# A change to a kernel

A Trainium2 kernel in raw Bass. Each change is traced through the code before it is run; then its result is given, and at the end why.

## The inputs

From the reference program:

~~~python
kernel_name = 'mk_metaformer_d4_conv_nhwc768_r4_90e6b5'
~~~

The reference program's inputs, by name, type and shape:

~~~text
x: float32 [1, 16, 16, 192]
L0_conv_wq: float32 [12, 16, 192]
L0_conv_bq: float32 [12, 16]
L0_conv_wk: float32 [12, 16, 192]
L0_conv_bk: float32 [12, 16]
L0_conv_wv: float32 [12, 16, 192]
L0_conv_bv: float32 [12, 16]
L0_conv_rel_pos_h: float32 [31, 16]
L0_conv_rel_pos_w: float32 [31, 16]
L0_conv_proj_w: float32 [192, 192]
L0_conv_proj_b: float32 [192]
L0_ffn_Wg: float32 [192, 8]
L0_ffn_W1: float32 [8, 192, 768]
L0_ffn_b1: float32 [8, 768]
L0_ffn_W2: float32 [8, 768, 192]
L0_ffn_b2: float32 [8, 192]
L1_conv_qkv_w: float32 [192, 576]
L1_conv_qkv_b: float32 [576]
L1_conv_proj_w: float32 [192, 192]
L1_conv_proj_b: float32 [192]
L1_conv_rel_pos_h: float32 [63, 16]
L1_conv_rel_pos_w: float32 [63, 16]
L1_ffn_Wr: float32 [192, 8]
L1_ffn_br: float32 [8]
L1_ffn_Wfc: float32 [8, 192, 768]
L1_ffn_bfc: float32 [8, 768]
L1_ffn_Wproj: float32 [8, 768, 192]
L1_ffn_bproj: float32 [8, 192]
L2_conv_qkv_w: float32 [192, 576]
L2_conv_qkv_b: float32 [576]
L2_conv_proj_w: float32 [192, 192]
L2_conv_proj_b: float32 [192]
L2_conv_rel_pos_h: float32 [63, 16]
L2_conv_rel_pos_w: float32 [63, 16]
L2_ffn_ln1_w: float32 [192]
L2_ffn_ln2_w: float32 [192]
L2_ffn_c_attn_w: float32 [576, 192]
L2_ffn_c_proj_w: float32 [192, 192]
L2_ffn_w_g: float32 [8, 192]
L2_ffn_c_fc: float32 [8, 192, 768]
L2_ffn_c_proj_e: float32 [8, 768, 192]
L3_conv_gate_w: float32 [8, 192]
L3_conv_w1: float32 [8, 768, 192]
L3_conv_b1: float32 [8, 768]
L3_conv_w2: float32 [8, 192, 768]
L3_conv_b2: float32 [8, 192]
L3_conv_ws1: float32 [768, 192]
L3_conv_bs1: float32 [768]
L3_conv_ws2: float32 [192, 768]
L3_conv_bs2: float32 [192]
L3_ffn_Wg_s: float32 [1, 192, 384]
L3_ffn_Wu_s: float32 [1, 192, 384]
L3_ffn_Wd_s: float32 [1, 384, 192]
L3_ffn_Wg_r: float32 [8, 192, 384]
L3_ffn_Wu_r: float32 [8, 192, 384]
L3_ffn_Wd_r: float32 [8, 384, 192]
L3_ffn_W_router: float32 [192, 8]
L3_ffn_expert_bias: float32 [8]
~~~

## The kernel

This version passes the check below. Parts that the changes do not touch are left out, as marked.

~~~python
from contextlib import ExitStack
import concourse.bass as bass
from concourse import mybir
F32 = mybir.dt.float32
U32 = mybir.dt.uint32
ALU = mybir.AluOpType
ACT = mybir.ActivationFunctionType
AX = mybir.AxisListType
P = 128
SIDE = 16
T = SIDE * SIDE
TT = T // P
C = 192
KC = 2
CH = C // KC
NH = 12
HD = C // NH
SLOT = 64
PAIRS = NH // 2
GROUPS = NH // 4
REL = 2 * SIDE - 1
RELS = 2 * REL
RELW = RELS * NH
RELH = RELW // KC
E = 8
HB = 3
CAP = 64
NEG = -3.0e38
CONST = {}
_at = 0
for _name, _n in (("ident", P), ("earlier", P), ("ones", P), ("iota", E), ("onehot", TT * 2 * SIDE), ("rowhot", TT * SIDE),
                  ("causal", TT * T)):
    CONST[_name] = slice(_at, _at + _n)
    _at += _n
CONST_W = _at
ATTN = (dict(rel=True, eps=1e-6), dict(rel=True, eps=1e-6), dict(rel=True, eps=1e-6), dict(rel=False, eps=1e-5))
MOE = (
    dict(n=8, act="relu", b=True, rbias=False, over_all=True, cap=False, eps=1e-5),
    dict(n=8, act="gelu_tanh", b=True, rbias=True, over_all=False, cap=False, eps=1e-5),
    dict(n=8, act="gelu", b=False, rbias=False, over_all=False, cap=True, eps=1e-5),
    dict(n=9, act="gelu", b=True, rbias=False, over_all=False, cap=False, eps=1e-6),
    dict(n=9, act="glu", b=False, rbias=True, over_all=False, cap=False, eps=1e-5),
)
BASE = [sum(m["n"] for m in MOE[:i]) for i in range(len(MOE) + 1)]
FUNC = {"relu": ACT.Relu, "gelu_tanh": ACT.Gelu_apprx_tanh, "gelu": ACT.Gelu, "glu": ACT.Silu}
BLOCKS = (("attn", 0), ("moe", 0), ("attn", 1), ("moe", 1), ("attn", 2), ("attn", 3), ("moe", 2), ("moe", 3), ("moe", 4))
def metaformer_kernel(nc, a, out):
    ctx = ExitStack()
    with ctx:
        def sb(name, shape, dt=F32):
            return ctx.enter_context(nc.sbuf_tensor(name, shape, dt))
        def sem(name):
            return ctx.enter_context(nc.semaphore(name))
# ... lines 54 to 61 left out
        xn = sb("xn", [P, TT, C])
        xT = sb("xT", [CH, KC, T])
        consts = sb("consts", [P, CONST_W])
        ident = consts[:, CONST["ident"]]
# ... lines 66 to 80 left out
        smask = sb("smask", [P, 2, TT, 2, T])
        nmax = sb("nmax", [P, 2, TT, 2])
        rsum = sb("rsum", [P, 2, TT, 2])
        rinv = sb("rinv", [P, 2, TT, 2])
        probs = sb("probs", [P, 2, TT, 2, T])
        pT = sb("pT", [P, 2, TT, 2, T])
        oT = sb("oT", [P, GROUPS, T])
        w1 = [sb(f"w1_{s}", [CH, KC * 768]) for s in range(2)]
        w2 = [sb(f"w2_{s}", [P, 2 * HB * C]) for s in range(2)]
        wr = sb("wr", [CH, 5, KC, E])
        rbias = sb("rbias", [P, 2, TT, E])
        b1 = sb("b1", [P, 3, 9 * 2 * HB])
        b2 = sb("b2", [9, 3, C])
        lnw = sb("lnw", [CH, 2, KC])
        hid = sb("hid", [P, 2 * HB, T])
# ... lines 96 to 101 left out
        expl = sb("expl", [P, TT, E])
        first = sb("first", [P, TT, E])
        sel = sb("sel", [P, TT, E])
        chosen = sb("chosen", [P, TT, E])
        den = sb("den", [P, TT])
        rden = sb("rden", [P, TT])
        valid = sb("valid", [P, TT, E])
        gates = sb("gates", [P, TT, E + 1])
        gT = sb("gT", [E + 1, T])
        scratch = nc.dram_tensor("rel_scratch", [3, T, RELW], F32, kind="Internal").ap()
        bank = [ctx.enter_context(nc.psum_tensor(f"bank{i}", [P, 512], F32)) for i in range(8)]
        B_QT0, B_QK, B_REL, B_V = 0, (1, 2), (3, 4, 5, 6), 7
        B_KT, B_QT = (0, 1, 2), (3, 4, 5)
        B_S, B_PT, B_O, B_PROJ = ((6, 7), (0, 1)), (2, 3), (4, 5, 4), 2
        B_H, B_Y, B_R, B_B2, B_LN = (0, 1, 2), (3, 4), 5, 6, 7
        x_in, c_in = sem("x_in"), sem("consts_in")
        aw_in = [sem(f"attn_weights_in{i}") for i in range(4)]
        mw_in = [sem(f"moe_small_in{i}") for i in range(5)]
        slot_in = [sem(f"expert_weights_in{s}") for s in range(2)]
        rel_out = [sem(f"rel_to_dram{t}") for t in range(TT)]
        rel_in = [sem(f"rel_from_dram{t}") for t in range(TT)]
        y_out = sem("result_out")
        dve_own, pool_own = sem("dve_own"), sem("pool_own")
        pool_ready = sem("pool_constants_ready")
        kst_ready = sem("k_onehots_ready")
# ... lines 127 to 139 left out
        proj_psum = sem("proj_psum")
        r_psum, negm_ready, expl_ready = sem("router_psum"), sem("neg_logit_max_ready"), sem("exp_logits_ready")
        sel_ready, pos_psum, gates_ready = sem("selection_ready"), sem("positions_psum"), sem("gates_ready")
        gT_psum, gT_ready, b2_psum = sem("gatesT_psum"), sem("gatesT_ready"), sem("b2_psum")
        h_psum, h_ready = sem("hidden_psum"), sem("hidden_ready")
        silu_ready, glu_ready = sem("silu_ready"), sem("glu_ready")
        y_psum, acc_done = sem("expert_out_psum"), sem("expert_out_added")
        def rel_ap(i, t, along):
            step_h, step_w = SIDE * RELW, RELW
            if along == 0:
                first_at, step_h = t * (SIDE // TT) * NH, step_h + NH
            else:
                first_at, step_w = REL * NH, step_w + NH
            return bass.AP(scratch.tensor, i * T * RELW + t * P * RELW + first_at,
                           [[step_h, SIDE // TT], [step_w, SIDE], [1, SIDE * NH]])
        def rel_keys_ap(kh):
            return bass.AP(scratch.tensor, kh * (RELW - NH) + (REL + SIDE - 1) * NH,
                           [[NH, SIDE], [SIDE * RELW, SIDE], [1, NH]])
        def rel_loads(n):
            return 16 * (1 + SIDE // TT) + 32 * n
        block = ctx.enter_context(nc.Block())
        @block.sync
        def _(sp):
            def load_expert(m, j, i):
                g = BASE[m] + i
                s = g % 2
                e = 2 * j + i
                if m or not isinstance(j, int) or j:
                    sp.wait_ge(y_psum, 2 * (2 * j + g - 1))
                n2 = a[f"M{m}_w2"].shape[2]
                sp.dma_start(w1[s][:, :], a[f"M{m}_w1"][bass.ds(e, 1)].rearrange("a p n -> (a p) n"))\
                    .then_inc(slot_in[s], 16)
                sp.dma_start(w2[s][:, 0:n2], a[f"M{m}_w2"][bass.ds(e, 1)].rearrange("a p n -> (a p) n"))\
                    .then_inc(slot_in[s], 16)
            def load_attn(i):
                sp.dma_start(wqkv[:, i], a[f"A{i}_wqkv"]).then_inc(aw_in[i], 16)
                sp.dma_start(wproj[:, i], a[f"A{i}_wproj"]).then_inc(aw_in[i], 16)
                if ATTN[i]["rel"]:
                    sp.dma_start(bq_col[:, i], a[f"A{i}_bq"]).then_inc(aw_in[i], 16)
                    sp.dma_start(reltab[:, i], a[f"A{i}_reltab"]).then_inc(aw_in[i], 16)
                    sp.dma_start(bqkv[:, i], a[f"A{i}_bqkv"].partition_broadcast(P)).then_inc(aw_in[i], 16)
                    sp.dma_start(bproj[:, i], a[f"A{i}_bproj"].partition_broadcast(P)).then_inc(aw_in[i], 16)
            def load_small(m):
                sp.dma_start(wr[:, m], a[f"M{m}_wr"]).then_inc(mw_in[m], 16)
                if MOE[m]["rbias"]:
                    for t in range(TT):
                        sp.dma_start(rbias[:, m // 4, t], a[f"M{m}_rbias"].partition_broadcast(P)).then_inc(mw_in[m], 16)
                if MOE[m]["b"]:
                    n = MOE[m]["n"]
                    k = (0, 1, None, 2)[m]
                    sp.dma_start(b1[:, k, 0:n * 2 * HB], a[f"M{m}_b1"]).then_inc(mw_in[m], 16)
                    sp.dma_start(b2[0:n, k], a[f"M{m}_b2"]).then_inc(mw_in[m], 16)
            sp.dma_start(x[:, :, :], a["x"].rearrange("(t p) c -> p t c", p=P)).then_inc(x_in, 16)
            sp.dma_start(consts[:, :], a["consts"]).then_inc(c_in, 16)
            load_attn(0)
            load_small(0)
            nrel = 0
            for kind, n in BLOCKS:
                if kind == "attn":
                    if n < 3:
                        for i in range(2):
                            load_expert(n, 0, i)
                        if n < 2:
                            load_attn(n + 1)
                            load_small(n + 1)
                        else:
                            load_attn(3)
                            for m in (2, 3, 4):
                                load_small(m)
                            sp.dma_start(lnw[:, :, :], a["lnw"]).then_inc(mw_in[2], 16)
                    if ATTN[n]["rel"]:
                        for t in range(TT):
                            sp.wait_ge(rel_dve, TT * n + t + 1)
                            sp.wait_ge(rel_act, TT * n + t + 1)
                            sp.dma_start(scratch[n, t * P:(t + 1) * P, :], relall[:, t].rearrange("p r n -> p (r n)"))\
                                .then_inc(rel_out[t], 16)
                        for t in range(TT):
                            sp.wait_ge(rel_out[t], 16 * (n + 1))
                            if n == 0 and t == 0:
                                sp.wait_ge(rel_out[1], 16)
                            for along in range(1 if n == 0 else 2):
                                sp.dma_start(rel[:, t, along].rearrange("p r n -> p (r n)"), rel_ap(n, t, along))\
                                    .then_inc(rel_in[t], 16)
                            for k in range(SIDE // TT if n == 0 else 0):
                                sp.dma_start(rel[k * SIDE:(k + 1) * SIDE, t, 1], rel_keys_ap(t * (SIDE // TT) + k))\
                                    .then_inc(rel_in[t], 16)
                else:
                    if n > 2:
                        for i in range(2):
                            load_expert(n, 0, i)
                    with sp.Fori(1, E // 2) as j:
                        for i in range(2):
                            load_expert(n, j, i)
                    if MOE[n]["n"] > E:
                        load_expert(n, E // 2, 0)
            sp.wait_ge(acc_done, 2 * BASE[-1])
            sp.dma_start(out.rearrange("(t p) c -> p t c", p=P), x[:, :, :]).then_inc(y_out, 16)
            sp.wait_ge(y_out, 16)
        @block.gpsimd
        def _(pool):
            own = [0]
            def then(ins):
                own[0] += 1
                ins.then_inc(pool_own, 1)
            def ln(n):
                pool.wait_ge(var_ready, n + 1)
                pool.tensor_tensor(rstd[:, :], var_eps[:, :], minus_half[:, :], ALU.pow).then_inc(rstd_ready, 1)
            pool.memset(minus_half[:, :], -0.5).then_inc(pool_own, 1)
            pool.wait_ge(pool_own, 1)
            ln(0)
            pool.memset(q_st[:, :, :, :], 0.0).then_inc(pool_ready, 1)
            pool.memset(k_st[:, :, :, :], 0.0).then_inc(pool_ready, 1)
            pool.memset(v_st[:, :, :, :], 0.0).then_inc(pool_ready, 1)
            pool.memset(kT[:, :, :, :], 0.0).then_inc(pool_ready, 1)
            pool.memset(gates[:, :, E:E + 1], 1.0).then_inc(pool_ready, 1)
            pool.wait_ge(c_in, 16)
            pool.wait_ge(pool_ready, 2)
            for t in range(TT):
                at = CONST["onehot"].start + t * 2 * SIDE
                oh = consts[:, at:at + SIDE].unsqueeze(1).broadcast_to([P, NH, SIDE])
                pool.tensor_copy(k_st[:, t, :, HD:HD + SIDE], oh).then_inc(kst_ready, 1)
                at = CONST["rowhot"].start + t * SIDE
                oh = consts[:, at:at + SIDE].unsqueeze(1).broadcast_to([P, NH, SIDE])
                pool.tensor_copy(q_st[:, t, :, HD + SIDE:HD + 2 * SIDE], oh).then_inc(kst_ready, 1)
            def attn(n):
                if n == 1:
                    pool.wait_ge(kT_psum, 3)
                    for t in range(TT):
                        at = CONST["onehot"].start + t * 2 * SIDE + SIDE
                        oh = consts[:, at:at + SIDE].unsqueeze(1).broadcast_to([P, NH, SIDE])
                        pool.tensor_copy(k_st[:, t, :, HD + SIDE:HD + 2 * SIDE], oh).then_inc(kst_ready, 1)
                if ATTN[n]["rel"]:
                    for t in range(TT):
                        pool.wait_ge(rel_in[t], rel_loads(n))
                        for along in range(2):
                            side = k_st if n == 0 and along else q_st
# ... lines 276 to 278 left out
                else:
                    pool.wait_ge(qT_psum, 3 * n)
                    pool.memset(q_st[:, :, :, HD:HD + 2 * SIDE], 0.0).then_inc(q_rel_ready, 1)
                for p in range(PAIRS):
                    g = n * PAIRS + p
                    pool.wait_ge(rinv_ready, g + 1)
                    for t in range(TT):
                        pr = probs[:, p % 2, t]
# ... lines 287 to 295 left out
                        ln(nln)
                        nln += 1
                    attn(n)
                else:
                    ln(nln)
                    nln += 1
        @block.scalar
        def _(act):
            def x_transposed(k, weight):
                act.wait_ge(xT_psum, k + 1)
                if weight is None:
                    act.activation(xT[:, :, :].rearrange("p k t -> p (k t)"), bank[B_LN][0:CH, :], ACT.Copy).then_inc(xT_ready, 1)
                else:
                    act.wait_ge(mw_in[2], 32)
                    act.activation(xT[:, 0], bank[B_LN][0:CH, 0:T], ACT.Copy, scale=lnw[:, weight, 0:1])
                    act.activation(xT[:, 1], bank[B_LN][0:CH, T:2 * T], ACT.Copy, scale=lnw[:, weight, 1:2]).then_inc(xT_ready, 1)
            def attn(n):
                if ATTN[n]["rel"]:
                    for t in range(TT):
                        act.wait_ge(rel_psum, 4 * n + 2 * t + 2)
                        act.activation(relall[:, t, :, NH // 2:NH],
                                       bank[B_REL[2 * t + 1]][:, 0:RELH].rearrange("p (r n) -> p r n", n=NH // 2),
                                       ACT.Copy).then_inc(rel_act, 1)
                if n == 0:
                    act.wait_ge(pool_ready, 4)
                for b in range(3):
                    act.wait_ge(kT_psum, 3 * n + b + 1)
                    act.activation(kT[0:SLOT, 2 * b:2 * b + 2, 0, :],
                                   bank[B_KT[b]][0:SLOT, :].rearrange("p (a t) -> p a t", a=2), ACT.Copy).then_inc(kT_act, 1)
                for b in (0, 2):
                    act.wait_ge(qT_psum, 3 * n + b + 1)
                    act.activation(qT[:, 2 * b:2 * b + 2, :].rearrange("p a t -> p (a t)"), bank[B_QT[b]][:, :], ACT.Copy).then_inc(qT_act, 1)
                def exps(p):
                    for t in range(TT):
                        act.wait_ge(nmax_ready, 2 * (n * PAIRS + p) + t + 1)
                        for h in range(2):
                            src = smask[:, p % 2, t, h] if n == 3 else bank[B_S[p % 2][t]][:, h * T:(h + 1) * T]
                            act.activation(probs[:, p % 2, t, h], src, ACT.Exp, bias=nmax[:, p % 2, t, h:h + 1],
                                           accum_out=rsum[:, p % 2, t, h:h + 1]).then_inc(exp_ready, 1)
                exps(0)
                exps(1)
                for p in range(PAIRS):
                    act.wait_ge(pT_psum, n * PAIRS + p + 1)
                    act.activation(pT[:, p % 2, 0].rearrange("p h t -> p (h t)"), bank[B_PT[0]][:, :], ACT.Copy).then_inc(pT_act, 1)
                    if p + 2 < PAIRS:
                        exps(p + 2)
                    if p % 2:
                        g = p // 2
                        act.wait_ge(o_psum, n * PAIRS + p + 1)
                        act.activation(oT[:, g, :], bank[B_O[g]][:, 0:T], ACT.Copy).then_inc(o_ready, 1)
            def moe(m):
                cfg = MOE[m]
                act.wait_ge(negm_ready, m + 1)
                for t in range(TT):
                    act.activation(expl[:, t, :], logits[:, t, :], ACT.Exp, bias=nmax_l[:, t:t + 1]).then_inc(expl_ready, 1)
                if cfg["b"]:
                    act.wait_ge(mw_in[m], {0: 48, 1: 80, 3: 48}[m])
                def expert(j, i):
                    g = BASE[m] + i
                    for b in range(HB):
                        act.wait_ge(h_psum, 3 * (2 * j + g) + b + 1)
                        if cfg["act"] == "glu":
                            act.activation(silu_g[:, b, :], bank[B_H[b]][:, 0:T], ACT.Silu).then_inc(silu_ready, 1)
                        elif not cfg["b"]:
                            act.activation(hid[:, 2 * b:2 * b + 2, :].rearrange("p c t -> p (c t)"), bank[B_H[b]][:, :],
                                           FUNC[cfg["act"]]).then_inc(h_ready, 1)
                        else:
                            k = (0, 1, None, 2)[m]
                            for c in range(2):
                                at = (2 * j + i) * 2 * HB + 2 * b + c
                                ins = act.activation(hid[:, 2 * b + c, :], bank[B_H[b]][:, c * T:(c + 1) * T],
                                                     FUNC[cfg["act"]], bias=b1[:, k, bass.ds(at, 1)])
                            ins.then_inc(h_ready, 1)
                for i in range(2):
                    expert(0, i)
                    if cfg["b"] and i == 0:
                        k = (0, 1, None, 2)[m]
                        act.wait_ge(gT_psum, (k + 1))
                        act.activation(gT[0:cfg["n"], :], bank[B_R][0:cfg["n"], T:2 * T], ACT.Copy).then_inc(gT_ready, 1)
                with act.Fori(1, E // 2) as j:
                    for i in range(2):
                        expert(j, i)
                if cfg["n"] > E:
                    expert(E // 2, 0)
# ... lines 380 to 385 left out
        def _(pe):
            def x_transposed(k, n):
                if k == 0:
                    pe.wait_ge(c_in, 16)
                for t in range(TT):
                    pe.wait_ge(xn_ready, 2 * n + t + 1)
                    for c in range(KC):
                        ins = pe.transpose(bank[B_LN][0:CH, c * T + t * P:c * T + (t + 1) * P],
                                           xn[:, t, c * CH:(c + 1) * CH], ident)
                ins.then_inc(xT_psum, 1)
            def attn(n, k):
                pe.wait_ge(aw_in[n], 96 if ATTN[n]["rel"] else 32)
                pe.wait_ge(xT_ready, k + 1)
                if ATTN[n]["rel"]:
# ... lines 400 to 441 left out
                def scores(p):
# ... lines 443 to 452 left out
                    for t in range(TT):
                        pe.matmul(bank[B_S[p % 2][t]][:, :], qT[:, p, t * P:(t + 1) * P],
                                  kT[:, p].rearrange("p h t -> p (h t)"), start=True, stop=True).then_inc(s_psum, 1)
                scores(0)
                scores(1)
# ... lines 458 to 483 left out
                    pe.wait_ge(o_ready, GROUPS * n + g + 1)
                for t in range(TT):
                    for g in range(GROUPS):
                        ins = pe.matmul(bank[B_PROJ][:, t * C:(t + 1) * C], oT[:, g, t * P:(t + 1) * P], wproj[:, n, g, :],
                                        start=(g == 0), stop=(g == GROUPS - 1))
                ins.then_inc(proj_psum, 1)
            def moe(m, k):
                cfg = MOE[m]
                pe.wait_ge(mw_in[m], {0: 48, 1: 80, 2: 32, 3: 48, 4: 48}[m])
                pe.wait_ge(xT_ready, k + 1)
                for t in range(TT):
                    for c in range(KC):
                        ins = pe.matmul(bank[B_R][:, t * E:(t + 1) * E], xT[:, c, t * P:(t + 1) * P], wr[:, m, c, :],
                                        start=(c == 0), stop=(c == KC - 1))
                ins.then_inc(r_psum, 1)
                def expert(j, i):
                    g = BASE[m] + i
                    s = g % 2
                    glu = cfg["act"] == "glu"
                    pe.wait_ge(slot_in[s], 32 * (j + g // 2 + 1))
                    for b in range(HB):
                        for c2 in range(2):
                            at = (2 * b + c2) * P
                            for c in range(KC):
                                ins = pe.matmul(bank[B_H[b]][:, c2 * T:(c2 + 1) * T], w1[s][:, c * 768 + at:c * 768 + at + P],
                                                xT[:, c, :], start=(c == 0), stop=(c == KC - 1))
                        ins.then_inc(h_psum, 1)
                    pe.wait_ge(acc_done, 2 * (2 * j + g))
                    nc2 = HB if glu else 2 * HB
                    for t in range(TT):
                        for c in range(nc2):
                            if t == 0 and glu:
                                pe.wait_ge(glu_ready, 3 * (2 * j + g - BASE[4]) + c + 1)
                            if t == 0 and not glu and c % 2 == 0:
                                pe.wait_ge(h_ready, 3 * (2 * j + g) + c // 2 + 1)
                            ins = pe.matmul(bank[B_Y[t]][:, 0:C], hid[:, c, t * P:(t + 1) * P], w2[s][:, c * C:(c + 1) * C],
                                            start=(c == 0), stop=(c == nc2 - 1))
                        ins.then_inc(y_psum, 1)
                for i in range(2):
                    expert(0, i)
                    if i == 0 and cfg["cap"]:
                        pe.wait_ge(sel_ready, 1)
                        earlier, ones = consts[:, CONST["earlier"]], consts[:, CONST["ones"]]
                        pe.matmul(bank[B_R][:, 64:64 + E], earlier, sel[:, 0, :], start=True, stop=True)
                        pe.matmul(bank[B_R][:, 64 + E:64 + 2 * E], ones, sel[:, 0, :], start=True, stop=False)
                        pe.matmul(bank[B_R][:, 64 + E:64 + 2 * E], earlier, sel[:, 1, :], start=False, stop=True)\
                            .then_inc(pos_psum, 1)
                    if cfg["b"]:
                        kb = (0, 1, None, 2)[m]
                        n = cfg["n"]
                        if i == 0:
                            pe.wait_ge(gates_ready, m + 1)
                            for t in range(TT):
                                ins = pe.transpose(bank[B_R][0:n, T + t * P:T + (t + 1) * P], gates[:, t, 0:n], ident)
                            ins.then_inc(gT_psum, 1)
                        else:
                            pe.wait_ge(gT_ready, kb + 1)
                            for t in range(TT):
                                ins = pe.matmul(bank[B_B2][:, t * C:(t + 1) * C], gT[0:n, t * P:(t + 1) * P], b2[0:n, kb, :],
                                                start=True, stop=True)
                            ins.then_inc(b2_psum, 1)
                with pe.Fori(1, E // 2) as j:
                    for i in range(2):
                        expert(j, i)
                if cfg["n"] > E:
                    expert(E // 2, 0)
# ... lines 550 to 557 left out
        def _(dve):
            own = [0]
            def then(ins):
                own[0] += 1
                ins.then_inc(dve_own, 1)
            def settle():
                dve.wait_ge(dve_own, own[0])
            def ln(n, src, eps, dst=xn):
                for t in range(TT):
                    then(dve.bn_stats(stats[:, t, :], src[:, t, :]))
                settle()
                for t in range(TT):
                    then(dve.bn_aggr(moments[:, t, :], stats[:, t, :]))
                settle()
                dve.tensor_scalar(var_eps[:, :], moments[:, :, 1], eps, None, ALU.add).then_inc(var_ready, 1)
                dve.wait_ge(rstd_ready, n + 1)
                for t in range(TT):
                    dve.tensor_scalar(dst[:, t, :], src[:, t, :], moments[:, t, 0:1], rstd[:, t:t + 1],
                                      ALU.subtract, ALU.mult).then_inc(xn_ready, 1)
            def attn(n):
# ... lines 578 to 625 left out
                def row_max(p):
                    for t in range(TT):
                        dve.wait_ge(s_psum, 2 * (n * PAIRS + p) + t + 1)
                        s = bank[B_S[p % 2][t]][:, :].rearrange("p (h k) -> p h k", h=2)
                        if n == 3:
                            at = CONST["causal"].start + t * T
                            mask = consts[:, at:at + T].unsqueeze(1).broadcast_to([P, 2, T])
                            then(dve.tensor_tensor(smask[:, p % 2, t], s, mask, ALU.add))
                            settle()
                            s = smask[:, p % 2, t]
                        dve.tensor_reduce(nmax[:, p % 2, t, :], s, AX.X, ALU.max, negate=True).then_inc(nmax_ready, 1)
                def recip(p):
                    dve.wait_ge(exp_ready, 4 * (n * PAIRS + p + 1))
                    dve.reciprocal(rinv[:, p % 2].rearrange("p t h -> p (t h)"), rsum[:, p % 2].rearrange("p t h -> p (t h)"))\
                        .then_inc(rinv_ready, 1)
# ... lines 641 to 643 left out
                for p in range(PAIRS):
                    if p + 1 < PAIRS:
                        recip(p + 1)
                    dve.wait_ge(pT_psum, n * PAIRS + p + 1)
                    dve.tensor_copy(pT[:, p % 2, 1].rearrange("p h t -> p (h t)"), bank[B_PT[1]][:, :]).then_inc(pT_dve, 1)
                    if p + 2 < PAIRS:
                        row_max(p + 2)
# ... lines 651 to 656 left out
            def moe(m):
# ... lines 658 to 669 left out
                settle()
                dve.tensor_scalar(nmax_l[:, :], top8[:, :, 0], -1.0, None, ALU.mult).then_inc(negm_ready, 1)
                for t in range(TT):
                    then(dve.max_index(top_i[:, t, :], top8[:, t, :], logits[:, t, :]))
# ... lines 674 to 679 left out
                for t in range(TT):
                    ins = dve.scalar_tensor_tensor(sel[:, t, :], iota, top_f[:, t, 1:2], first[:, t, :], ALU.is_equal, ALU.add)
                    if cfg["cap"] and t:
                        ins.then_inc(sel_ready, 1)
                    else:
                        then(ins)
                settle()
                if cfg["cap"]:
                    dve.wait_ge(sel_ready, 1)
                dve.wait_ge(expl_ready, 2 * (m + 1))
                then(dve.tensor_tensor(chosen[:, :, :], expl[:, :, :], sel[:, :, :], ALU.mult))
                settle()
                then(dve.tensor_reduce(den[:, :], (expl if cfg["over_all"] else chosen)[:, :, :], AX.X, ALU.add))
                settle()
                then(dve.reciprocal(rden[:, :], den[:, :]))
                settle()
                if cfg["cap"]:
                    dve.wait_ge(pos_psum, 1)
                    then(dve.tensor_scalar(valid[:, :, :], bank[B_R][:, 64:64 + TT * E].rearrange("p (t e) -> p t e", t=TT),
                                           float(CAP), None, ALU.is_lt))
                    settle()
                    then(dve.tensor_tensor(chosen[:, :, :], chosen[:, :, :], valid[:, :, :], ALU.mult))
                    settle()
                for t in range(TT):
                    ins = dve.tensor_scalar(gates[:, t, 0:E], chosen[:, t, :], rden[:, t:t + 1], None, ALU.mult)
                    if t == 0:
                        then(ins)
                ins.then_inc(gates_ready, 1)
                settle()
                dve.wait_ge(gates_ready, m + 1)
                def expert(j, i):
                    g = BASE[m] + i
                    if cfg["act"] == "glu":
                        for b in range(HB):
                            dve.wait_ge(silu_ready, 3 * (2 * j + i) + b + 1)
                            dve.tensor_tensor(hid[:, b, :], silu_g[:, b, :], bank[B_H[b]][:, T:2 * T], ALU.mult)\
                                .then_inc(glu_ready, 1)
                    for t in range(TT):
                        dve.wait_ge(y_psum, 2 * (2 * j + g) + t + 1)
                        dve.scalar_tensor_tensor(x[:, t, :], bank[B_Y[t]][:, 0:C], gates[:, t, bass.ds(2 * j + i, 1)],
                                                 x[:, t, :], ALU.mult, ALU.add).then_inc(acc_done, 1)
                if m == 2:
                    then(dve.tensor_tensor(x[:, :, :], x[:, :, :], tln[:, :, :], ALU.add))
                    settle()
                for i in range(2):
                    expert(0, i)
                if cfg["b"]:
                    k = (0, 1, None, 2)[m]
                    dve.wait_ge(b2_psum, k + 1)
                    dve.wait_ge(acc_done, 2 * (BASE[m] + 2))
                    then(dve.tensor_tensor(x[:, :, :], bank[B_B2][:, 0:TT * C].rearrange("p (t c) -> p t c", t=TT), x[:, :, :], ALU.add))
                    settle()
# ... lines 732 to 734 left out
                if cfg["n"] > E:
                    expert(E // 2, 0)
                dve.wait_ge(acc_done, 2 * BASE[m + 1])
            dve.wait_ge(x_in, 16)
            nln = 0
# ... lines 740 to 751 left out
def _layout(i):
    import numpy as np
    def rows(w):
        return np.ascontiguousarray(w.reshape(KC, CH, -1).transpose(1, 0, 2))
    def heads_padded(w):
        p = np.zeros((GROUPS, 4, 32, w.shape[1]), w.dtype)
        p[:, :, :HD] = w.reshape(GROUPS, 4, HD, -1)
        return np.ascontiguousarray(p.reshape(GROUPS, P, -1).transpose(1, 0, 2))
    def rel_table(th, tw, n):
        t = np.zeros((NH // KC, HD, RELS, NH // KC), th.dtype)
        tw = tw[:REL]
        both = np.concatenate([th[:REL], tw if n else tw[::-1]], 0).T
        for h in range(NH // KC):
            t[h, :, :, h] = both
        return np.ascontiguousarray(t.reshape(CH, RELH))
    def up(w):
        return np.ascontiguousarray(w.reshape(w.shape[0], KC, CH, -1).transpose(0, 2, 1, 3).reshape(w.shape[0], CH, -1))
    def down(w):
        n = w.shape[0]
        return np.ascontiguousarray(w.reshape(n, -1, P, C).transpose(0, 2, 1, 3).reshape(n, P, -1))
    def cols(b):
        return np.ascontiguousarray(b.reshape(b.shape[0], -1, P).transpose(2, 0, 1).reshape(P, -1))
# ... lines 774 to 786 left out
    w1 = [i["L0_ffn_W1"], i["L1_ffn_Wfc"], i["L2_ffn_c_fc"],
          np.concatenate([i["L3_conv_w1"], i["L3_conv_ws1"][None]], 0).transpose(0, 2, 1)]
    w2 = [i["L0_ffn_W2"], i["L1_ffn_Wproj"], i["L2_ffn_c_proj_e"],
          np.concatenate([i["L3_conv_w2"], i["L3_conv_ws2"][None]], 0).transpose(0, 2, 1)]
# ... lines 791 to 801 left out
    a["lnw"] = np.ascontiguousarray(np.stack([i["L2_ffn_ln1_w"], i["L2_ffn_ln2_w"]], 0).reshape(2, KC, CH).transpose(2, 0, 1))
    c = np.zeros((P, CONST_W), np.float32)
    c[:, CONST["ident"]] = np.eye(P)
    c[:, CONST["earlier"]] = np.triu(np.ones((P, P)), 1)
    c[:, CONST["ones"]] = 1.0
    c[:, CONST["iota"]] = np.arange(E)
    tok = np.arange(T)
    hot = np.zeros((T, 2, SIDE), np.float32)
    hot[tok, 0, SIDE - 1 - tok // SIDE] = 1.0
    hot[tok, 1, SIDE - 1 - tok % SIDE] = 1.0
    c[:, CONST["onehot"]] = hot.reshape(TT, P, 2 * SIDE).transpose(1, 0, 2).reshape(P, -1)
    row = (tok[:, None] // SIDE == np.arange(SIDE)).astype(np.float32)
    c[:, CONST["rowhot"]] = row.reshape(TT, P, SIDE).transpose(1, 0, 2).reshape(P, -1)
# ... lines 815 to 818 left out
def kernel(**inputs):
# ... lines 820 to 825 left out
    for name, v in _layout({k: _np.asarray(v) for k, v in inputs.items()}).items():
        v = _np.ascontiguousarray(v)
        arrays[f"in_{name}_dram"] = v
        args[name] = nc.dram_tensor(f"in_{name}_dram", v.shape, _mybir.dt.from_np(v.dtype), kind="ExternalInput").ap()
    out = nc.dram_tensor("out_dram", (T, C), F32, kind="ExternalOutput").ap()
# ... lines 831 to 834 left out
~~~

## The check

Each version is built for the chip and then run in the instruction-level simulator with its race detector on. The run must end, and the outputs must be finite and agree with the reference within bounds. A version can fail by a data race, a semaphore race, a deadlock, NaN or inf, wrong values, a read of memory that it has not written, or a refusal by the build. The simulator fills memory that was never written with NaN and refuses most reads of bytes that still belong to an earlier tile.

## Change 1, to the kernel above

~~~diff
--- before.py
+++ after.py
@@ -28,7 +28,7 @@
 NEG = -3.0e38
 CONST = {}
 _at = 0
-for _name, _n in (("ident", P), ("earlier", P), ("ones", P), ("iota", E), ("onehot", TT * 2 * SIDE), ("rowhot", TT * SIDE),
+for _name, _n in (("ident", P), ("earlier", P), ("ones", P), ("iota", E), ("onehot", TT * 2 * SIDE), ("rowhot", TT * SIDE), ("places", 64),
                   ("causal", TT * T)):
     CONST[_name] = slice(_at, _at + _n)
     _at += _n
@@ -41,7 +41,10 @@
     dict(n=9, act="gelu", b=True, rbias=False, over_all=False, cap=False, eps=1e-6),
     dict(n=9, act="glu", b=False, rbias=True, over_all=False, cap=False, eps=1e-5),
 )
-BASE = [sum(m["n"] for m in MOE[:i]) for i in range(len(MOE) + 1)]
+BASE = [sum(m["n"] for m in MOE[:i] if not m["cap"]) for i in range(len(MOE) + 1)]
+EP = E // 2
+SHIFT = (0, 0, 0, 0, 1)
+USED = ((0, 0), (4, 4), (8, 8), (10, 10), (15, 14))
 FUNC = {"relu": ACT.Relu, "gelu_tanh": ACT.Gelu_apprx_tanh, "gelu": ACT.Gelu, "glu": ACT.Silu}
 BLOCKS = (("attn", 0), ("moe", 0), ("attn", 1), ("moe", 1), ("attn", 2), ("attn", 3), ("moe", 2), ("moe", 3), ("moe", 4))
 def metaformer_kernel(nc, a, out):
@@ -85,8 +88,8 @@
         probs = sb("probs", [P, 2, TT, 2, T])
         pT = sb("pT", [P, 2, TT, 2, T])
         oT = sb("oT", [P, GROUPS, T])
-        w1 = [sb(f"w1_{s}", [CH, KC * 768]) for s in range(2)]
-        w2 = [sb(f"w2_{s}", [P, 2 * HB * C]) for s in range(2)]
+        w1 = [sb(f"w1_{s}", [CH, KC * 768]) for s in range(4)]
+        w2 = [sb(f"w2_{s}", [P, 2 * HB * C]) for s in range(4)]
         wr = sb("wr", [CH, 5, KC, E])
         rbias = sb("rbias", [P, 2, TT, E])
         b1 = sb("b1", [P, 3, 9 * 2 * HB])
@@ -105,19 +108,27 @@
         chosen = sb("chosen", [P, TT, E])
         den = sb("den", [P, TT])
         rden = sb("rden", [P, TT])
-        valid = sb("valid", [P, TT, E])
+        place = sb("place", [P, TT, E])
         gates = sb("gates", [P, TT, E + 1])
         gT = sb("gT", [E + 1, T])
+        disp = probs[:, 0].rearrange("p t h k -> p t (h k)")
+        comb = probs[:, 1].rearrange("p t h k -> p t (h k)")
+        combT = pT[:, 0].rearrange("p t h k -> p (t h) k")
+        xdT = pT[0:CH, 1].rearrange("p t h k -> p t (h k)")
+        hplace = smask[:, 0].rearrange("p t h k -> p (t h k)")[:, 0:768]
+        hplaceT = hid[:, 0:HB, :].rearrange("p c t -> p (c t)")
+        yplace = smask[:, 1].rearrange("p t h k -> p (t h k)")[:, 0:C]
         scratch = nc.dram_tensor("rel_scratch", [3, T, RELW], F32, kind="Internal").ap()
         bank = [ctx.enter_context(nc.psum_tensor(f"bank{i}", [P, 512], F32)) for i in range(8)]
         B_QT0, B_QK, B_REL, B_V = 0, (1, 2), (3, 4, 5, 6), 7
         B_KT, B_QT = (0, 1, 2), (3, 4, 5)
         B_S, B_PT, B_O, B_PROJ = ((6, 7), (0, 1)), (2, 3), (4, 5, 4), 2
         B_H, B_Y, B_R, B_B2, B_LN = (0, 1, 2), (3, 4), 5, 6, 7
+        B_XD, B_HP, B_HT, B_YP, B_SUM = (0, 1), ((0, 1), (2, 3)), (5, 6), 7, 4
         x_in, c_in = sem("x_in"), sem("consts_in")
         aw_in = [sem(f"attn_weights_in{i}") for i in range(4)]
         mw_in = [sem(f"moe_small_in{i}") for i in range(5)]
-        slot_in = [sem(f"expert_weights_in{s}") for s in range(2)]
+        slot_in = [sem(f"expert_weights_in{s}") for s in range(4)]
         rel_out = [sem(f"rel_to_dram{t}") for t in range(TT)]
         rel_in = [sem(f"rel_from_dram{t}") for t in range(TT)]
         y_out = sem("result_out")
@@ -143,6 +154,12 @@
         gT_psum, gT_ready, b2_psum = sem("gatesT_psum"), sem("gatesT_ready"), sem("b2_psum")
         h_psum, h_ready = sem("hidden_psum"), sem("hidden_ready")
         silu_ready, glu_ready = sem("silu_ready"), sem("glu_ready")
+        disp_ready, comb_ready = sem("dispatch_ready"), sem("combine_ready")
+        xd_psum, xd_act, xd_dve = sem("dispatched_psum"), sem("dispatched_act"), sem("dispatched_dve")
+        combT_psum, combT_act, combT_dve = sem("combT_psum"), sem("combT_act"), sem("combT_dve")
+        hp_psum, hp_ready = sem("pair_hidden_psum"), sem("pair_hidden_ready")
+        hpT_psum, hpT_act, hpT_dve = sem("pair_hiddenT_psum"), sem("pair_hiddenT_act"), sem("pair_hiddenT_dve")
+        yp_psum, yp_ready, sum_psum = sem("pair_out_psum"), sem("pair_out_ready"), sem("sum_psum")
         y_psum, acc_done = sem("expert_out_psum"), sem("expert_out_added")
         def rel_ap(i, t, along):
             step_h, step_w = SIDE * RELW, RELW
@@ -161,11 +178,19 @@
         @block.sync
         def _(sp):
             def load_expert(m, j, i):
-                g = BASE[m] + i
-                s = g % 2
                 e = 2 * j + i
-                if m or not isinstance(j, int) or j:
-                    sp.wait_ge(y_psum, 2 * (2 * j + g - 1))
+                s = (i + SHIFT[m]) % 2
+                first = isinstance(j, int) and j == 0
+                if m == 2:
+                    s = e % 4
+                    if e < 2:
+                        sp.wait_ge(y_psum, 2 * (BASE[m] + i - 1))
+                    elif e >= 4:
+                        sp.wait_ge(yp_psum, e // 2 - 1)
+                elif m == 3 and first:
+                    sp.wait_ge(yp_psum, 3)
+                elif m or not first:
+                    sp.wait_ge(y_psum, 2 * (2 * j + BASE[m] + i - 1))
                 n2 = a[f"M{m}_w2"].shape[2]
                 sp.dma_start(w1[s][:, :], a[f"M{m}_w1"][bass.ds(e, 1)].rearrange("a p n -> (a p) n"))\
                     .then_inc(slot_in[s], 16)
@@ -197,6 +222,9 @@
             for kind, n in BLOCKS:
                 if kind == "attn":
                     if n < 3:
+                        if n == 2:
+                            load_expert(2, 1, 0)
+                            load_expert(2, 1, 1)
                         for i in range(2):
                             load_expert(n, 0, i)
                         if n < 2:
@@ -227,6 +255,10 @@
                     if n > 2:
                         for i in range(2):
                             load_expert(n, 0, i)
+                    if n == 2:
+                        for e in range(4, E):
+                            load_expert(n, e // 2, e % 2)
+                        continue
                     with sp.Fori(1, E // 2) as j:
                         for i in range(2):
                             load_expert(n, j, i)
@@ -299,6 +331,14 @@
                 else:
                     ln(nln)
                     nln += 1
+                    if n == 2:
+                        pool.wait_ge(gates_ready, n + 1)
+                        for t in range(TT):
+                            pool.wait_ge(disp_ready, t + 1)
+                            pool.tensor_tensor(comb[:, t].rearrange("p (e c) -> p e c", e=E),
+                                               disp[:, t].rearrange("p (e c) -> p e c", e=E),
+                                               gates[:, t, 0:E].unsqueeze(2).broadcast_to([P, E, CAP]), ALU.mult)\
+                                .then_inc(comb_ready, 1)
         @block.scalar
         def _(act):
             def x_transposed(k, weight):
@@ -343,6 +383,24 @@
                         g = p // 2
                         act.wait_ge(o_psum, n * PAIRS + p + 1)
                         act.activation(oT[:, g, :], bank[B_O[g]][:, 0:T], ACT.Copy).then_inc(o_ready, 1)
+            def places():
+                act.wait_ge(xd_psum, 1)
+                act.activation(xdT[:, 0], bank[B_XD[0]][0:CH, :], ACT.Copy, scale=lnw[:, 1, 0:1]).then_inc(xd_act, 1)
+                def gelu(ep):
+                    for b in range(2):
+                        act.wait_ge(hp_psum, 2 * ep + b + 1)
+                        if ep and b:
+                            act.wait_ge(hpT_psum, 2 * ep)
+                        act.activation(hplace[:, b * 384:(b + 1) * 384], bank[B_HP[ep % 2][b]][:, 0:384], ACT.Gelu)\
+                            .then_inc(hp_ready, 1)
+                gelu(0)
+                act.wait_ge(combT_psum, 2)
+                act.activation(combT[:, 2:4, :].rearrange("p a t -> p (a t)"), bank[B_HT[1]][:, :], ACT.Copy).then_inc(combT_act, 1)
+                for ep in range(EP):
+                    act.wait_ge(hpT_psum, 2 * ep + 1)
+                    act.activation(hplaceT[:, 0:384], bank[B_HT[0]][:, 0:384], ACT.Copy).then_inc(hpT_act, 1)
+                    if ep + 1 < EP:
+                        gelu(ep + 1)
             def moe(m):
                 cfg = MOE[m]
                 act.wait_ge(negm_ready, m + 1)
@@ -366,6 +424,8 @@
                                 ins = act.activation(hid[:, 2 * b + c, :], bank[B_H[b]][:, c * T:(c + 1) * T],
                                                      FUNC[cfg["act"]], bias=b1[:, k, bass.ds(at, 1)])
                             ins.then_inc(h_ready, 1)
+                if cfg["cap"]:
+                    return places()
                 for i in range(2):
                     expert(0, i)
                     if cfg["b"] and i == 0:
@@ -487,6 +547,81 @@
                         ins = pe.matmul(bank[B_PROJ][:, t * C:(t + 1) * C], oT[:, g, t * P:(t + 1) * P], wproj[:, n, g, :],
                                         start=(g == 0), stop=(g == GROUPS - 1))
                 ins.then_inc(proj_psum, 1)
+            def places():
+                pe.wait_ge(sel_ready, 1)
+                earlier, ones = consts[:, CONST["earlier"]], consts[:, CONST["ones"]]
+                pe.matmul(bank[B_R][:, 64:64 + E], earlier, sel[:, 0, :], start=True, stop=True)
+                pe.matmul(bank[B_R][:, 64 + E:64 + 2 * E], ones, sel[:, 0, :], start=True, stop=False)
+                pe.matmul(bank[B_R][:, 64 + E:64 + 2 * E], earlier, sel[:, 1, :], start=False, stop=True)\
+                    .then_inc(pos_psum, 1)
+                for t in range(TT):
+                    pe.wait_ge(disp_ready, t + 1)
+                    for c in range(KC):
+                        ins = pe.matmul(bank[B_XD[c]][0:CH, :], xn[:, t, c * CH:(c + 1) * CH], disp[:, t],
+                                        start=(t == 0), stop=(t == TT - 1))
+                ins.then_inc(xd_psum, 1)
+                def up(ep):
+                    for ab in range(2):
+                        s = (2 * ep + ab) % 4
+                        pe.wait_ge(slot_in[s], 32 * ((USED[2][s] if s < 2 else 0) + ep // 2 + 1))
+                    for b in range(2):
+                        for c in range(KC):
+                            for ab in range(2):
+                                e = 2 * ep + ab
+                                ins = pe.matmul(bank[B_HP[ep % 2][b]][ab * CAP:(ab + 1) * CAP, 0:384],
+                                                xdT[:, c, e * CAP:(e + 1) * CAP],
+                                                w1[e % 4][:, c * 768 + b * 384:c * 768 + (b + 1) * 384],
+                                                start=(c == 0), stop=(c == KC - 1))
+                        ins.then_inc(hp_psum, 1)
+                def add(ep):
+                    pe.wait_ge(yp_ready, ep + 1)
+                    if ep == 0:
+                        pe.wait_ge(combT_act, 1)
+                        pe.wait_ge(combT_dve, 1)
+                    for t in range(TT):
+                        ins = pe.matmul(bank[B_SUM][:, t * C:(t + 1) * C], combT[:, ep, t * P:(t + 1) * P], yplace,
+                                        start=(ep == 0 and t == 0), stop=(ep == EP - 1), skip_group_check=True)
+                    if ep == EP - 1:
+                        ins.then_inc(sum_psum, 1)
+                pe.wait_ge(xd_act, 1)
+                pe.wait_ge(xd_dve, 1)
+                up(0)
+                for t in range(TT):
+                    pe.wait_ge(comb_ready, t + 1)
+                for b in range(2):
+                    for p in range(2):
+                        for t in range(TT):
+                            ep = 2 * b + p
+                            ins = pe.transpose(bank[B_HT[b]][:, p * T + t * P:p * T + (t + 1) * P],
+                                               comb[:, t, ep * P:(ep + 1) * P], ident)
+                    ins.then_inc(combT_psum, 1)
+                for ep in range(EP):
+                    if ep + 1 < EP:
+                        up(ep + 1)
+                    for b in range(2):
+                        pe.wait_ge(hp_ready, 2 * ep + b + 1)
+                        if ep == 0 and b == 0:
+                            pe.wait_ge(combT_dve, 1)
+                        if ep == 0 and b == 1:
+                            pe.wait_ge(combT_act, 1)
+                        for c in range(HB):
+                            ins = pe.transpose(bank[B_HT[b]][:, c * P:(c + 1) * P],
+                                               hplace[:, (b * HB + c) * P:(b * HB + c + 1) * P], ident)
+                        ins.then_inc(hpT_psum, 1)
+                    if ep:
+                        add(ep - 1)
+                    for c in range(2 * HB):
+                        if c == 0:
+                            pe.wait_ge(hpT_act, ep + 1)
+                        if c == HB:
+                            pe.wait_ge(hpT_dve, ep + 1)
+                        for ab in range(2):
+                            ins = pe.matmul(bank[B_YP][ab * CAP:(ab + 1) * CAP, 0:C],
+                                            hplaceT[:, c * P + ab * CAP:c * P + (ab + 1) * CAP],
+                                            w2[(2 * ep + ab) % 4][:, c * C:(c + 1) * C],
+                                            start=(c == 0), stop=(c == 2 * HB - 1))
+                    ins.then_inc(yp_psum, 1)
+                add(EP - 1)
             def moe(m, k):
                 cfg = MOE[m]
                 pe.wait_ge(mw_in[m], {0: 48, 1: 80, 2: 32, 3: 48, 4: 48}[m])
@@ -498,9 +633,9 @@
                 ins.then_inc(r_psum, 1)
                 def expert(j, i):
                     g = BASE[m] + i
-                    s = g % 2
+                    s = (i + SHIFT[m]) % 2
                     glu = cfg["act"] == "glu"
-                    pe.wait_ge(slot_in[s], 32 * (j + g // 2 + 1))
+                    pe.wait_ge(slot_in[s], 32 * (j + USED[m][s] + 1))
                     for b in range(HB):
                         for c2 in range(2):
                             at = (2 * b + c2) * P
@@ -519,15 +654,10 @@
                             ins = pe.matmul(bank[B_Y[t]][:, 0:C], hid[:, c, t * P:(t + 1) * P], w2[s][:, c * C:(c + 1) * C],
                                             start=(c == 0), stop=(c == nc2 - 1))
                         ins.then_inc(y_psum, 1)
+                if cfg["cap"]:
+                    return places()
                 for i in range(2):
                     expert(0, i)
-                    if i == 0 and cfg["cap"]:
-                        pe.wait_ge(sel_ready, 1)
-                        earlier, ones = consts[:, CONST["earlier"]], consts[:, CONST["ones"]]
-                        pe.matmul(bank[B_R][:, 64:64 + E], earlier, sel[:, 0, :], start=True, stop=True)
-                        pe.matmul(bank[B_R][:, 64 + E:64 + 2 * E], ones, sel[:, 0, :], start=True, stop=False)
-                        pe.matmul(bank[B_R][:, 64 + E:64 + 2 * E], earlier, sel[:, 1, :], start=False, stop=True)\
-                            .then_inc(pos_psum, 1)
                     if cfg["b"]:
                         kb = (0, 1, None, 2)[m]
                         n = cfg["n"]
@@ -686,6 +816,16 @@
                 settle()
                 if cfg["cap"]:
                     dve.wait_ge(sel_ready, 1)
+                if cfg["cap"]:
+                    dve.wait_ge(pos_psum, 1)
+                    then(dve.scalar_tensor_tensor(place[:, :, :], bank[B_R][:, 64:64 + TT * E].rearrange("p (t e) -> p t e", t=TT),
+                                                  1.0, sel[:, :, :], ALU.add, ALU.mult))
+                    settle()
+                    for t in range(TT):
+                        dve.tensor_tensor(disp[:, t].rearrange("p (e c) -> p e c", e=E),
+                                          consts[:, CONST["places"]].unsqueeze(1).broadcast_to([P, E, CAP]),
+                                          place[:, t, :].unsqueeze(2).broadcast_to([P, E, CAP]), ALU.is_equal)\
+                            .then_inc(disp_ready, 1)
                 dve.wait_ge(expl_ready, 2 * (m + 1))
                 then(dve.tensor_tensor(chosen[:, :, :], expl[:, :, :], sel[:, :, :], ALU.mult))
                 settle()
@@ -693,13 +833,6 @@
                 settle()
                 then(dve.reciprocal(rden[:, :], den[:, :]))
                 settle()
-                if cfg["cap"]:
-                    dve.wait_ge(pos_psum, 1)
-                    then(dve.tensor_scalar(valid[:, :, :], bank[B_R][:, 64:64 + TT * E].rearrange("p (t e) -> p t e", t=TT),
-                                           float(CAP), None, ALU.is_lt))
-                    settle()
-                    then(dve.tensor_tensor(chosen[:, :, :], chosen[:, :, :], valid[:, :, :], ALU.mult))
-                    settle()
                 for t in range(TT):
                     ins = dve.tensor_scalar(gates[:, t, 0:E], chosen[:, t, :], rden[:, t:t + 1], None, ALU.mult)
                     if t == 0:
@@ -718,9 +851,22 @@
                         dve.wait_ge(y_psum, 2 * (2 * j + g) + t + 1)
                         dve.scalar_tensor_tensor(x[:, t, :], bank[B_Y[t]][:, 0:C], gates[:, t, bass.ds(2 * j + i, 1)],
                                                  x[:, t, :], ALU.mult, ALU.add).then_inc(acc_done, 1)
-                if m == 2:
+                if cfg["cap"]:
                     then(dve.tensor_tensor(x[:, :, :], x[:, :, :], tln[:, :, :], ALU.add))
+                    dve.wait_ge(xd_psum, 1)
+                    dve.tensor_scalar(xdT[:, 1], bank[B_XD[1]][0:CH, :], lnw[:, 1, 1:2], None, ALU.mult).then_inc(xd_dve, 1)
+                    dve.wait_ge(combT_psum, 1)
+                    dve.tensor_copy(combT[:, 0:2, :].rearrange("p a t -> p (a t)"), bank[B_HT[0]][:, :]).then_inc(combT_dve, 1)
+                    for ep in range(EP):
+                        dve.wait_ge(hpT_psum, 2 * ep + 2)
+                        dve.tensor_copy(hplaceT[:, 384:768], bank[B_HT[1]][:, 0:384]).then_inc(hpT_dve, 1)
+                        dve.wait_ge(yp_psum, ep + 1)
+                        dve.tensor_copy(yplace, bank[B_YP][:, 0:C]).then_inc(yp_ready, 1)
+                    dve.wait_ge(sum_psum, 1)
                     settle()
+                    then(dve.tensor_tensor(x[:, :, :], bank[B_SUM][:, 0:TT * C].rearrange("p (t c) -> p t c", t=TT), x[:, :, :], ALU.add))
+                    settle()
+                    return
                 for i in range(2):
                     expert(0, i)
                 if cfg["b"]:
@@ -805,6 +951,7 @@
     c[:, CONST["earlier"]] = np.triu(np.ones((P, P)), 1)
     c[:, CONST["ones"]] = 1.0
     c[:, CONST["iota"]] = np.arange(E)
+    c[:, CONST["places"]] = np.arange(1, CAP + 1)
     tok = np.arange(T)
     hot = np.zeros((T, 2, SIDE), np.float32)
     hot[tok, 0, SIDE - 1 - tok // SIDE] = 1.0
~~~

### Trace

1. The diff, in order.
- `CONST` gains `places` (64 columns). `BASE` drops the cap layer: 0, 8, 16, 16, 25, 34. `EP`=4, `SHIFT` and `USED` are new.
- `w1`, `w2`, `slot_in` go from 2 to 4. `place` replaces `valid`. `disp`, `comb`, `combT`, `xdT`, `hplace`, `hplaceT`, `yplace` are views of `probs`, `pT`, `smask`, `hid`.
- New bank names: XD 0,1; HP (0,1),(2,3); HT 5,6; YP 7; SUM 4. New semaphores for each hand-over.
- SP: new slot and wait rules, early loads of experts 2 and 3, static loads of 4 to 7.
- Pool makes `comb`. ACT and PE get `places()`. PE `expert` gets a new slot index and count. DVE makes `place` and `disp`, loses `valid`, and evacuates in layer 2.
- `_layout` fills `places` with 1..64.

2. Do the counters still match `BASE` now that layer 2 adds no `y_psum`, `h_psum`, `h_ready` or `acc_done`? After layers 0 and 1, `y_psum` and `acc_done` are 32, `h_psum` 48. Layer 3's first expert has g=16: PE waits `acc_done` 32, ACT waits `h_psum` 49, DVE waits `y_psum` 33. The bias step waits 2*(16+2)=36. Layer 4 starts at 25 and `glu_ready` subtracts `BASE[4]`. SP's last wait is 68 = 2*(8+8+9+9). The counts agree.

3. Slot fills. Slot 0: 4+4 fills before layer 2, then experts 0 and 4 (10), then five in layer 3 (15). Slot 1: 8, 10, 14. These are `USED`. Layer 4's expert 0 takes slot 1 by `SHIFT`, waiting 32*(0+14+1). In layer 2, ep=0 waits 32*9 and ep=2 waits 32*10 on slots 0,1; slots 2,3 wait 32 for ep=1 and 64 for ep=3.

4. Can a load overwrite weights in use?
- Layer 2 experts 0,1 wait `y_psum` 30 and 32, the last readers of slots 0 and 1 in layer 1. Experts 2,3 enter unused slots.
- Experts 4,5 wait `yp_psum` 1, experts 6,7 wait 2: ep 0 and ep 1 have finished.
- Layer 3's first two wait `yp_psum` 3, after ep=2. Its j=1, i=0 waits 34.
- Layer 4: 48 for slot 1 (layer 3 expert 7, g=23) and 50 for slot 0 (expert 8).

PE waits a slot's full 32 multiple before use and the reload waits on that use, so two fills never mix on one semaphore.

5. Positions. `place` is (pos+1)*sel, with one PSUM input. Values 1..64 match one column of `places`; zero and anything above 64 match none, so this is pos < `CAP`. Removing `valid` leaves `gates` unmasked, but `comb` = `disp`*`gates` masks it, and `den` was computed before the mask in the old code too. `settle()` follows `place`, and `sel_ready` covers `sel`.

6. Views. `probs[:, 0]` flattens to [128, 2, 512], and E*CAP is 512. `combT` is [128, 4, 256]; `xdT` is [96, 2, 512]; `hplace` 768 of 1024 columns; `hplaceT` 3*256=768. Earlier users belong to attention 3 or layer 1; the normalisation and router that precede layer 2 depend on the projection, which follows those reads on PE. Parts of attention are left out, but the printed `proj_psum` comes after the o and p work.

7. Dispatch. PE multiplies `xn` (128 tokens by 96) by `disp[:, t]` into banks 0 and 1, start at t=0 and stop at t=1. `xn` is unscaled, so `lnw[:, 1, c]` is applied at evacuation, c=0 by ACT and c=1 by DVE. DVE has no own wait for `lnw`; `xd_psum` comes from PE after `pe.wait_ge(mw_in[m], ...)` with 32 for m=2, which includes the `lnw` load. The chain closes it. That layer 2 uses weight 1 in `x_transposed` is in left-out lines; `ln2_w` stands at index 1.

8. Up products. For c, then ab, two groups interleave in one bank, on partitions 0..63 and 64..127. Does the second `start` clear the first group's bits? The Trainium skill's PSUM page says the clear covers the bank times the quadrants written, and groups in different quadrants are independent: 0,1 against 2,3. YP in bank 7 has the same form. Output start 64 is a legal column tile. Both contract the same rows, so they are column tiles, not row tiles.

9. The sum bank. Only ep=0, t=0 has `start=True`; it clears bank 4. t=1 covers columns 192..383 without start, finds bits clear and overwrites. ep 1..3 add to both. `skip_group_check=True` is set there. The arithmetic is right.

10. Bank hand-overs.
- `up(0)` rewrites banks 0,1 after `xd_act` and `xd_dve`. `up(2)` rewrites them after `hp_ready` 2, waited in ep=0; `up(3)` rewrites 2,3 after `hp_ready` 4.
- HT: ep=0 waits `combT_dve` for bank 5 and `combT_act` for bank 6; ep=1 follows `hpT_act` 1 and `hpT_dve` 1.
- Bank 5 also held the positions; `comb` depends on `disp`, hence on DVE's read of them.
- YP: ep=1 writes bank 7 after `add(0)` waited `yp_ready` 1. At ep=0 bank 7's earlier ACT read precedes `xT_ready`.

11. SBUF hand-overs. ACT writes `hplace[0:384]` of ep=1 after `hpT_psum` 1, and `[384:768]` after `hpT_psum` 2, both transposes done. `hplaceT` for ep=1 is written after `hpT_psum` 3 and 4; PE matmuls complete in program order, so ep=0's down products are finished. `yplace` for ep=1 waits `yp_psum` 2, which follows `add(0)` on PE. At ep=3 ACT waits 7 and DVE 8, the last values.

12. Deadlock? DVE gives `disp`, then `gates`, then waits `xd_psum`. PE needs `disp_ready` for it, then `xd_act` and `xd_dve`, then `comb_ready`, which Pool gives from `gates_ready` 3. ACT runs `gelu(0)` after `up(0)`, then needs `combT_psum` 2, which PE gives before any wait on `hp_ready`. DVE's `combT_dve` comes before its loop. `up(2)` needs experts 4,5, loaded after `yp_psum` 1, already issued. No cycle appears.

13. Layout. Transposing `comb` chunk ep=2b+p into column p*256+t*128 of HT[b] gives `combT[:, ep]`. `hplaceT` chunk c holds hidden rows c*128 with (ab, place) columns, matching `w2` chunk c. `w1` columns c*768+b*384 cover 768 hidden units.

14. The end of layer 2: DVE waits `sum_psum` and settles the `tln` add before the last add to `x`, then settles and returns. Layer 3 writes banks 0..4 only after `xT_ready` built on that `x`. Pool's operands are all SBUF.

15. No fault was found. The riskiest access is the reuse of bank 5 for positions, `comb` transposes and hidden transposes; `pe.wait_ge(comb_ready, t + 1)`, `pe.wait_ge(combT_dve, 1)` and `pe.wait_ge(hpT_act, ep + 1)` close it. The remaining doubt is the interleaved groups in one bank, and the left-out lines. The forecast is a pass.

Verdict before the run: it passes the check (chance of passing: 86 in 100).

### Result

The version passed the check.

## Why change 1 passed

A near version failed with a data race:

~~~text
RaceCondition: Single-core race (core 0)
WRITE(smask) without proper synchronization with prior op READ(smask) which is PE instruction #979, but this WRITE is only synchronized with PE instructions through #978.
Prior Instruction I-2420 :  PE Matmult wait:S[combT_act]>=1 out=[dt.float32@bank6_set:[[512, 128], [1, 128]]] in=[dt.float32@consts_set:[[1064, 128], [1, 128]], dt.float32@smask_set+384:[[2048, 128], [1, 128]]] start_tensor_calc=True stop_tensor_calc=True is_transpose=True tile_size=(128, 128) tile_position=(0, 0) 
[cut]
~~~

From that version to this one:

~~~diff
--- before.py
+++ after.py
@@ -390,4 +390,6 @@
                     for b in range(2):
                         act.wait_ge(hp_psum, 2 * ep + b + 1)
+                        if ep and b:
+                            act.wait_ge(hpT_psum, 2 * ep)
                         act.activation(hplace[:, b * 384:(b + 1) * 384], bank[B_HP[ep % 2][b]][:, 0:384], ACT.Gelu)\
                             .then_inc(hp_ready, 1)
~~~

The likeliest break was the reuse of `hplace`, a view of `smask`. ACT fills columns 384 to 767 for the next pair while PE may still be transposing the previous pair's values. In this version `if ep and b: act.wait_ge(hpT_psum, 2 * ep)` orders them. Each pair's transposes raise `hpT_psum` twice, so at ep=1 the value 2 means both halves of pair 0 have been read.

The near version lacks those two lines. Its message names a prior PE transpose with `wait:S[combT_act]>=1` that reads `smask_set+384` into bank 6. That fits the first transpose of ep=0, b=1. The unordered write is named only as `WRITE(smask)`; it is likely `gelu(1)` at b=1.

What ACT had waited for was `hpT_psum` 1, the end of the b=0 transposes, which likely is the "through #978". It also waits for `hp_psum` 4, but PE issues `up(1)` before those transposes, so that value does not cover them.

The first half needs no extra line: `act.wait_ge(hpT_psum, 2 * ep + 1)` in the loop before `gelu(ep + 1)` covers it.

The deciding rule comes from the message, that a write must be synchronised with the prior read. The Trainium skill agrees that engines run independently and are ordered only by semaphores. The near version on a chip: not run.

The trace in hindsight. The forecast was right. Step 11 decided it: "`[384:768]` after `hpT_psum` 2" is the order that the near version lacked, though the step gave the value without quoting the line. Step 15 called bank 5 "the riskiest access"; its closing lines do hold, but the near version shows `hplace` to be the place that broke. Step 6 rested partly on attention lines left out, and step 7 on left-out lines for the weight used in layer 2. The result settles, for the build and simulator, the doubt about interleaved groups in one bank and the left-out lines.

To carry over. When a producer engine refills a two-part buffer for the next trip, check each part against the semaphore of the reads of that same part: a count from the matmuls feeding the refill says nothing about transposes that PE issues after them.
